# A change to a kernel

A Trainium2 kernel in raw Bass. Each change is traced through the code before it is run; then its result is given, and at the end why.

## The kernel

This version passes the check below. Parts that the changes do not touch are left out, as marked.

~~~python
from contextlib import ExitStack, nullcontext
import concourse.bass as bass
from concourse import mybir
F32 = mybir.dt.float32
F16 = mybir.dt.float16
BF16 = mybir.dt.bfloat16
I32 = mybir.dt.int32
U32 = mybir.dt.uint32
U8 = mybir.dt.uint8
ALU = mybir.AluOpType
ACT = mybir.ActivationFunctionType
AX = mybir.AxisListType
P = 128
EPS = 1e-5
MASKED = -1e30
def perceiver_layer(nc, x, ctx_in, mask, q_w, q_b, k_w, k_b, v_w, v_b, Uq, Vq, bq, Uk, Vk, bk, Uv, Vv, bv,
                    rw1, rb1, rw2, rb2, w1, b1, w2, b2, out):
    B, SQ, D = x.shape
    SK = ctx_in.shape[1]
    XH = 16
    XD = D // XH
    H, DH, R = Uq.shape
    E, _, HID = w1.shape
    DC = D // P
    NT = B * SQ // P
    KT = B * SK // P
    HC = HID // P
    NTOK = B * SQ
# ... lines 29 to 32 left out
    WSCALE = 64.0
# ... lines 34 to 39 left out
    XSCALE = XD ** -0.5
    SSCALE = DH ** -0.5
    VW = XD + 1
    Y_BANK, X_BANK = 4, 5
    es = ExitStack()
    with es:
        def sb(name, shape, dt=F32):
            return es.enter_context(nc.sbuf_tensor(name, shape, dt))
        def sem(name):
            return es.enter_context(nc.semaphore(name))
        xs = sb("xs", [P, NT, D])
        xn = sb("xn", [P, NT, D])
        xnT = sb("xnT", [P, DC, NTOK])
# ... lines 53 to 59 left out
        before = sb("before", [P, P], F16)
# ... lines 61 to 71 left out
        qbias = sb("qbias", [P, DC])
# ... lines 73 to 105 left out
        onehotT = sb("onehotT", [P, 4, NTOK], F16)
        xg = sb("xg", [P, 2, 2, DC, P], F16)
        h32 = sb("h32", [P, 2, 4 * P])
        s_xT = h32[:, :, :].rearrange("p a n -> p (a n)").rearrange("p (t c n) -> p t c n", t=NT, c=DC)
# ... lines 110 to 115 stand in the diff
            return attn.enter_context(nc.sbuf_tensor(name, shape, dt))
        ctx_ring = asb("ctx_ring", [P, 8, NTOK])
        ctx_sb = ctx_ring[:, 0:4].rearrange("p a n -> p (a n)").rearrange("p (g k d) -> p g k d", g=2, d=D)
        ctx_hi, ctx_lo = (ctx_ring[:, 4 + 2 * l:6 + 2 * l].rearrange("p a n -> p (a n)").bitcast(F16).rearrange(
            "p (c g n) -> p c g n", c=DC, g=2) for l in range(2))
        wT = asb("wT", [P, DC, D])
        wkv = asb("wkv", [P, 2, 2, DC, D], F16)
        wraw = asb("wraw", [P, 3, DC, D])
# ... lines 124 to 127 left out
        vb_all = asb("vb_all", [P, D])
        qh = asb("qh", [P, DC, NTOK], F16)
        ql = asb("ql", [P, DC, NTOK], F16)
        KV_ONLY = 4 * (8 * NTOK + DC * D + 3 * DC * D + 3 * DC * P + 6 * DC * R + P + D) + 2 * (4 * DC * D + 2 * DC * NTOK)
# ... lines 132 to 135 left out
        mask_row = asb("mask_row", [P, B * SK], BF16)
# ... lines 137 to 139 left out
        mask_i = prob[0:1].rearrange("p u g k -> p (u g k)").bitcast(I32)
# ... lines 141 to 162 left out
        ps = es.enter_context(nc.psum_tensor("ps", [P, 8, 512], F32))
# ... lines 164 to 189 left out
        in_x, in_brow, in_mask, in_uv, in_misc, in_vb = (
            sem(n) for n in ("in_x", "in_brow", "in_mask", "in_uv", "in_misc", "in_vb"))
        mask_spread = sem("mask_spread")
        qhi_out = sem("qhi_out")
        parity_ready = sem("parity_ready")
        qbias_ready = sem("qbias_ready")
        in_w = [sem(f"in_w{i}") for i in range(3)]
        in_ctx = [sem(f"in_ctx{i}") for i in range(4)]
# ... lines 198 to 205 left out
        xn_ready = sem("xn_ready")
        dve_step = sem("dve_step")
# ... lines 208 to 213 stand in the diff
        q_out = sem("q_out")
        qbd_ready = sem("qbd_ready")
        qbd_hi_ready = sem("qbd_hi_ready")
        ct_done = sem("ct_done")
        ct_hi_d = sem("ct_hi_d")
        ct_out_a = sem("ct_out_a")
# ... lines 220 to 285 left out
        turn_out = sem("turn_out")
        h_done = sem("h_done")
        h_act = sem("h_act")
        h_hi = sem("h_hi")
        h_lo = sem("h_lo")
        y_done = sem("y_done")
        y_act = sem("y_act")
        y_hi = sem("y_hi")
        y_pair = sem("y_pair")
        sum_done = sem("sum_done")
        all_summed = sem("all_summed")
        out_ready = sem("out_ready")
        stored = sem("stored")
# ... lines 299 to 315 left out
        QB, KB, SQB, SKB, RB, EB = 0, DC, 2 * DC, 3 * DC, 4 * DC, 4 * DC + HC
        CONSTS = 20
        @block.sync
        def _(sp):
            ctx_g = ctx_in.rearrange("b (k p) d -> p (b k) d", p=P)
            sp.dma_start(xs[:, :, :], x.rearrange("(t b) s d -> (b s) t d", b=2)).then_inc(in_x, 16)
            for i, w in enumerate((q_w, k_w, v_w)):
                sp.dma_start(wraw[:, i], w.rearrange("(c p) d -> p c d", p=P)).then_inc(in_w[i], 16)
            for n in range(2):
                sp.dma_start(ctx_sb[:, n], ctx_g[:, 4 * n:4 * n + 4]).then_inc(in_ctx[n], 16)
            for a, r in ((q_b, 0), (k_b, DC)):
                sp.dma_start(brow[r:r + DC, :], a.rearrange("(c p) -> c p", p=P)).then_inc(in_brow, 16)
            for a, r in ((bq, SQB), (bk, SKB)):
                sp.dma_start(brow[r:r + DC, :], a.rearrange("(c h) d -> c (h d)", c=DC)).then_inc(in_brow, 16)
            sp.dma_start(brow[RB:RB + HC, :], rb1.rearrange("(c p) -> c p", p=P)).then_inc(in_brow, 16)
            sp.dma_start(brow[EB:EB + E * HC, :], b1.rearrange("e (c p) -> (e c) p", p=P)).then_inc(in_brow, 16)
            sp.dma_start(mask_i[:, :], mask.rearrange("b k -> (b k)").unsqueeze(0)).then_inc(in_mask, 16)
            for i, a in enumerate((Vq, Vk, Vv, Uq, Uk, Uv)):
                sp.dma_start(uv[:, i], a.rearrange("(c h) r d -> (h r) c d", c=DC)).then_inc(in_uv, 16)
            sp.dma_start(vb_all[:, :], v_b.partition_broadcast(P)).then_inc(in_vb, 16)
            sp.dma_start(bv_all[:, :], bv.rearrange("h d -> (h d)").partition_broadcast(P)).then_inc(in_misc, 16)
# ... lines 337 to 348 stand in the diff
                if k == 0:
                    src = rw1.rearrange("(c p) h -> p c h", p=P)
                else:
                    src = (w1, w2)[(k - 1) % 2][(k - 1) // 2].rearrange("(c p) h -> p c h", p=P)
# ... lines 353 to 362 stand in the diff
            def link(ins):
                step[0] += 1
                ins.then_inc(consts, 1)
                pool.wait_ge(consts, step[0])
# ... lines 367 to 404 left out
            def small_context(n):
                pool.wait_ge(ct_hi_d, n + 1)
                pool.wait_ge(ct_out_a, n + 1)
                if n >= 2:
                    pool.wait_ge(v_done, 2 * (n - 1))
                pool.tensor_scalar(ctx_small[:, :, n % 2, :], ctx_hi[:, :, n % 2, :], 1 / WSCALE, 1.0,
                                   ALU.mult, ALU.mult).then_inc(ct_small, 1)
            small_context(0)
            pool.wait_ge(in_uv, 96)
            pool.wait_ge(wt_done, 3)
            for i in range(6):
                pool.tensor_tensor(uvbd[:, i].rearrange("p c (h r) -> p c h r", r=R),
                                   uv[:, i].unsqueeze(2).broadcast_to([P, DC, P // DH, R]),
                                   blockmask[:, :].unsqueeze(1).unsqueeze(3).broadcast_to([P, DC, P // DH, R]),
                                   ALU.mult).then_inc(bd_ready, 1)
# ... lines 420 to 422 left out
            for t in range(NT):
                pool.tensor_tensor(xs[:, t, :], xs[:, t, :], vb_all[:, :], ALU.add).then_inc(vb_added, 1)
            small_context(2)
            small_context(3)
            def high(k):
                pool.wait_ge(in_stage[k % STAGE], 16 * (k // STAGE + 1))
                pool.tensor_scalar(parts(k)[0], stage[:, k % STAGE, :], WSCALE, 1.0, ALU.mult,
                                   ALU.mult).then_inc(split_hi_p, 1)
            def scale(k):
                w = stage[:, k % STAGE, :]
                wait_high_part(pool, k)
                pool.tensor_scalar(w, w, WSCALE, 1.0, ALU.mult, ALU.mult).then_inc(chunk_scaled, 1)
            def low(k):
                hi, lo = parts(k)
                pool.wait_ge(chunk_scaled, LOW_BY_POOL.index(k) + 1)
                pool.tensor_tensor(lo, stage[:, k % STAGE, :], hi, ALU.subtract).then_inc(split_lo_p, 1)
# ... lines 439 to 443 left out
            def add_value_bias(t):
                pool.wait_ge(xn_ready, xn_count(1, t))
                pool.wait_ge(in_misc, 48)
                pool.tensor_tensor(xs[:, t, :], xs[:, t, :], bv_all[:, :], ALU.add).then_inc(bv_added, 1)
# ... lines 448 to 472 left out
            for t in range(NT):
# ... lines 474 to 476 left out
                pool.tensor_tensor(x3p[:, 1, t, :], xn[:, t, :], x3p[:, 0, t, :], ALU.subtract).then_inc(x3p_lo, 1)
# ... lines 478 to 493 left out
            extras = pool.value_load(owner[0:1, EXTRA:], min_val=0, max_val=EXTRA)
# ... lines 495 to 500 stand in the diff
            for i in range(3):
                pe.wait_ge(in_w[i], 16)
                for dc in range(DC):
                    for oc in range(DC):
                        m = pe.transpose(ps[:, i, (dc * DC + oc) * P:(dc * DC + oc + 1) * P],
                                         wraw[:, i, oc, dc * P:(dc + 1) * P], ident[:, :])
                m.then_inc(wt_done, 1)
            for i in range(2):
                for j in range(2):
                    t = 2 * i + j
                    pe.wait_ge(xn_ready, xn_count(0, t))
                    for dc in range(DC):
                        m = pe.transpose(ps[:, 4 + i, (dc * 2 + j) * P:(dc * 2 + j + 1) * P],
                                         xn[:, t, dc * P:(dc + 1) * P], ident[:, :])
                m.then_inc(xt_done, 1)
            def turn_context(n):
                pe.wait_ge(in_ctx[n], 16)
                if n:
                    pe.wait_ge(ct_out_d, n)
                    pe.wait_ge(ct_out_a, n)
# ... lines 521 to 532 stand in the diff
                        m = pe.transpose(ps[:, 6 + k // 4, (k % 4) * P:(k % 4 + 1) * P], uvbd[:, 3 + i, c, :],
                                         ident[:, :])
                m.then_inc(ut_done, 1)
            def compose_uv():
                pe.wait_ge(ut_out, 1)
                for i in range(3):
                    for c in range(DC):
                        k = i * DC + c
# ... lines 541 to 556 stand in the diff
                    pe.wait_ge(mask_ready, 1)
                    pe.wait_ge(mask_spread, 48)
                    pe.wait_ge(qbd_ready, 1)
                    pe.wait_ge(qbd_hi_ready, 1)
                    if u == 0:
                        pe.wait_ge(ct_out_d, 4)
                        pe.wait_ge(ct_out_a, 4)
# ... lines 564 to 569 left out
                for i in range(2):
                    one = slice(rows[i].start, rows[i].start + 1)
                    pe.matmul(ps[:, 2 * (u % 2) + i, :], ones_bf[one, :], mask_row[one, 2 * t * SK:2 * (t + 1) * SK],
                              start=True, stop=False, skip_group_check=True)
                for j in range(2):
                    b = 2 * t + j
                    keys = slice(b * SK, (b + 1) * SK)
                    for lhs, rhs in ((qbd_lo, kT_hi), (qbd_hi, kT_lo), (qbd_hi, kT_hi)):
                        for i in range(2):
                            m = pe.matmul(ps[:, 2 * (u % 2) + i, j * SK:(j + 1) * SK], lhs[rows[i], c, b, :, :],
                                          rhs[rows[i], c, keys], start=False, stop=(j == 1 and rhs is kT_hi and lhs is qbd_hi),
                                          skip_group_check=True)
                m.then_inc(sc_done, 1)
            for n in range(4):
                if n + 1 < 4:
                    turn_context(n + 1)
                pe.wait_ge(ct_out_d, n + 1)
                pe.wait_ge(ct_out_a, n + 1)
# ... lines 588 to 594 stand in the diff
                for oc in range(DC):
                    if n:
                        pe.wait_ge(k_lo_out, DC * (n - 1) + oc + 1)
                    i = 0
                    for dc in range(DC):
                        for wl, c_part in part_pairs:
                            m = pe.matmul(ps[:, 2 + oc, :], wkv[:, wl, 0, dc, oc * P:(oc + 1) * P],
                                          c_part[:, dc, n % 2, :], start=(i == 0), stop=(i == 3 * DC - 1))
                            i += 1
                    m.then_inc(k_done, 1)
# ... lines 605 to 610 stand in the diff
                            for wl, c_part in part_pairs:
                                m = pe.matmul(ps[:, 4 + j, i * D:(i + 1) * D],
                                              c_part[:, dc, n % 2, (2 * j + i) * P:(2 * j + i + 1) * P],
                                              wkv[:, wl, 1, dc, :], start=(k == 0), stop=(k == 3 * DC - 1))
# ... lines 615 to 737 left out
            def keep_warm(bank, n):
                for i in range(n):
                    pe.matmul(ps[:, bank, :].rearrange("p (a n) -> p a n", a=4), ones16[:, :],
                              ident16[:, :].unsqueeze(1).broadcast_to([P, 4, P]), start=True, stop=True,
                              skip_group_check=True)
# ... lines 743 to 824 left out
            def turn(b):
                if b:
                    pe.wait_ge(turn_out, b)
# ... lines 828 to 859 left out
            def output_chunk(b, hc, bank=Y_BANK):
                if hc == 0:
                    wait_high_part(pe, 2 * min(b, E - 1) + 2)
                    wait_low_part(pe, 2 * min(b, E - 1) + 2)
                    if b and bank == Y_BANK:
                        pe.wait_ge(y_pair, b)
                if hc % 4 == 0:
                    pe.wait_ge(h_lo, 2 * b + hc // 4 + 1)
                for hl, wl in ((1, 0), (0, 1), (0, 0)):
                    m = pe.matmul(ps[:, bank, 0:D], hp[:, b % 2, hl, hc, :], weights(expert(b), 2 + wl, hc * D, D),
                                  start=(hc == 0 and hl == 1), stop=(hc == HC - 1 and hl == wl == 0))
                if hc == HC - 1:
                    m.then_inc(y_done, 1)
# ... lines 873 to 875 left out
            def output(b, bank=Y_BANK):
                for hc in range(HC):
                    output_chunk(b, hc, bank)
            def hidden_around_output(b):
                for hc in range(HC + 4):
                    if hc >= 4:
# ... lines 882 to 898 stand in the diff
            turn(0)
            hidden(0)
# ... lines 901 to 905 left out
            def start_sums():
                pe.wait_ge(wet_out, 1)
                for t in range(NT):
                    pe.matmul(ps[:, t // 2, (t % 2) * D:(t % 2 + 1) * D], weT[:, t, :], b2_sb[:, :],
                              start=(t % 2 == 0), stop=False, skip_group_check=True)
            for b in range(E - 1):
# ... lines 912 to 918 left out
                output(b)
                if b == 0:
                    start_sums()
                if b:
                    combine(b - 1)
# ... lines 924 to 930 stand in the diff
                        load_expert(b + 2)
                        gather_and_turn(b + 2)
                        hidden_around_output(b)
                        combine(b - 1)
                        chain(b + 1)
                    with pe.Else():
                        hidden_around_output(b)
                        combine(b - 1)
                        close(b + 1)
                else:
                    hidden_around_output(b)
                    combine(b - 1)
                    close(b + 1)
            with pe.If(extras > 0):
                chain(E - 1)
            with pe.Else():
# ... lines 947 to 952 stand in the diff
            for i in range(2):
                act.wait_ge(xt_done, i + 1)
                act.copy(xnT[:, :, 2 * i * P:(2 * i + 2) * P], ps[:, 4 + i, :].rearrange("p (c n) -> p c n", c=DC)).then_inc(xt_out, 1)
            def split(k):
                act.wait_ge(in_stage[k % STAGE], 16 * (k // STAGE + 1))
                act.mul(parts(k)[0], stage[:, k % STAGE, :], WSCALE).then_inc(split_hi, 1)
            def turned_context(n):
# ... lines 960 to 966 stand in the diff
                    act.wait_ge(pt_done, 2 * (u - 2) + 2)
                for i in range(2):
                    for j in range(2):
                        m = act.activation(prob[:, u % 2, i, j * SK:(j + 1) * SK],
                                           ps[:, 2 * (u % 2) + i, j * SK:(j + 1) * SK],
# ... lines 972 to 977 stand in the diff
                if n == 3:
# ... lines 979 to 985 stand in the diff
                    act.wait_ge(v_done, 2 * n + j + 1)
                    if n == 0:
                        act.wait_ge(consts, 11)
# ... lines 989 to 1000 stand in the diff
                    for h2 in range(2):
                        m = act.mul(qbd_hi[:, :, :, h2, :], qh[:, :, :].rearrange("p c (b q) -> p c b q", b=B),
                                    parity[:, h2:h2 + 1])
                    m.then_inc(qbd_hi_ready, 1)
                if n == 1:
                    act.wait_ge(ut_done, 1)
                    act.copy(uT[:, 0:2], ps[:, 6, :].rearrange("p (i c n) -> p i c n", i=2, c=DC))
                    act.copy(uT[:, 2], ps[:, 7, 0:DC * P].rearrange("p (c n) -> p c n", c=DC)).then_inc(ut_out, 1)
            def probs_turned(u):
# ... lines 1010 to 1012 left out
                act.copy(pT[:, u % 2, 0], ps[:, 4, :].rearrange("p (k q) -> p k q", k=4)).then_inc(pt_out_a, 1)
            def x1_turned(t):
                act.wait_ge(x2t_done, t + 1)
                act.copy(s_xT[:, t], ps[:, 2 * t, 0:D].rearrange("p (c n) -> p c n", c=DC)).then_inc(x2t_out, 1)
            def queries_keys_values(t):
                act.wait_ge(sq_done, t + 1)
                for dst, first, at in ((s_q, SQB, 0), (s_k, SKB, D)):
                    for c in range(DC):
                        m = act.activation(dst[:, t, c, :], ps[:, 2 * t + 1, at + c * P:at + (c + 1) * P], ACT.Identity,
                                           bias=biasT[:, first + c:first + c + 1])
                m.then_inc(sq_out, 1)
                act.wait_ge(skv_done, t + 1)
                act.copy(s_v[:, t, :, 0:DH], ps[:, 2 * t, D:2 * D].rearrange("p (h d) -> p h d", d=DH)).then_inc(skv_out, 1)
# ... lines 1026 to 1028 left out
            def self_probs(t):
                act.wait_ge(spt_done, t + 1)
                act.copy(s_pT[:, t], ps[:, 2 * t, :].rearrange("p (g q) -> p g q", g=4)).then_inc(spt_out, 1)
            def x2_turned(t):
                act.wait_ge(xn_ready, xn_count(2, t))
                act.wait_ge(x3t_done, t + 1)
                act.copy(x3T[:, 0, :, t * P:(t + 1) * P], ps[:, 2 * t, 0:D].rearrange("p (c n) -> p c n", c=DC)).then_inc(x3t_hi_out, 1)
                act.copy(x3p[:, 0, t, :], xn[:, t, :]).then_inc(x3p_hi, 1)
# ... lines 1037 to 1060 left out
            def router_silu(hc):
# ... lines 1062 to 1064 left out
                act.activation(r32[:, hc % 2, :], ps[:, hc % 3, 0:TAIL * P], ACT.Silu,
                               bias=biasT[:, RB + hc:RB + hc + 1], scale=1 / WSCALE).then_inc(r1_act, 1)
# ... lines 1067 to 1071 left out
            for half in range(2):
                act.wait_ge(r1_done, HC + half + 1)
                for i in range(4):
                    hc = 4 * half + i
                    m = act.activation(h32[:, half, i * P:(i + 1) * P], ps[:, (3, 5)[half], i * P:(i + 1) * P],
                                       ACT.Silu, bias=biasT[:, RB + hc:RB + hc + 1], scale=1 / WSCALE)
# ... lines 1078 to 1082 left out
            def gathered(b):
# ... lines 1084 to 1086 left out
                act.copy(xg[:, b % 2], ps[:, 5, :].rearrange("p (l c n) -> p l c n", l=2, c=DC)).then_inc(xg_out, 1)
            def hidden(b):
                if b >= E:
                    expert = act.value_load(owner[0:1, b - E:b - E + 1], min_val=0, max_val=E - 1)
                for half in range(2):
                    act.wait_ge(h_done, 2 * b + half + 1)
                    for i in range(4):
                        biases = biasT[:, EB:EB + E * HC].rearrange("p (e c) -> p e c", c=HC)[:, :, 4 * half + i]
                        bias = biases[:, b:b + 1] if b < E else biases[:, bass.ds(expert, 1)]
# ... lines 1096 to 1105 stand in the diff
            gathered(1)
            split(9)
            hidden(0)
            for b in range(E - 1):
# ... lines 1110 to 1121 left out
                output(b)
# ... lines 1123 to 1130 left out
            def chain(b):
                if b + 2 < NBLK:
                    with act.If(extras > b + 2 - E):
                        gathered(b + 2)
                        hidden(b + 1)
                        output(b)
                        chain(b + 1)
# ... lines 1138 to 1152 stand in the diff
            def link(ins):
                step[0] += 1
                ins.then_inc(dve_step, 1)
                dve.wait_ge(dve_step, step[0])
            def norm_stats(n, t):
                link(dve.bn_stats(stats[:, n, t, :], xs[:, t, :]))
                link(dve.bn_aggr(mv[:, n, t, :], stats[:, n, t, :]))
                dve.tensor_scalar(vareps[:, n, t:t + 1], mv[:, n, t, 1:2], EPS, None, ALU.add).then_inc(var_ready, 1)
            def norm_apply(n, t):
                dve.wait_ge(rstd_ready, xn_count(n, t))
                dve.tensor_scalar(xn[:, t, :], xs[:, t, :], mv[:, n, t, 0:1], rstd[:, n, t:t + 1],
                                  ALU.subtract, ALU.mult).then_inc(xn_ready, 1)
            dve.wait_ge(in_x, 16)
            for t in range(NT):
# ... lines 1167 to 1198 stand in the diff
            def split(k):
                wait_high_part(dve, k)
                hi, lo = parts(k)
                dve.scalar_tensor_tensor(out=lo, in0=stage[:, k % STAGE, :], scalar=WSCALE, in1=hi,
                                         op0=ALU.mult, op1=ALU.subtract).then_inc(split_lo_d, 1)
# ... lines 1204 to 1209 left out
            for n in range(4):
# ... lines 1211 to 1214 left out
                for oc in range(DC):
                    dve.wait_ge(k_hi_out, DC * n + oc + 1)
                    dve.scalar_tensor_tensor(out=kT_lo[:, oc, n * 512:(n + 1) * 512], in0=ps[:, 2 + oc, :],
                                             scalar=biasT[:, KB + oc:KB + oc + 1],
# ... lines 1219 to 1229 stand in the diff
                    for h2 in range(2):
                        m = dve.tensor_scalar(qbd_lo[:, :, :, h2, :], ql[:, :, :].rearrange("p c (b q) -> p c b q", b=B),
                                              parity[:, h2:h2 + 1], None, ALU.mult)
# ... lines 1233 to 1238 left out
            def add_heads(o, recip, width, n, t, ready):
                link(dve.reciprocal(recip, o[:, :, width]))
                link(dve.tensor_tensor(o[:, :, 0:width], o[:, :, 0:width],
                                       recip.unsqueeze(2).broadcast_to([P, D // width, width]), ALU.mult))
                stream = xs[:, t, :].rearrange("p (h d) -> p h d", d=width)
                dve.tensor_tensor(stream, o[:, :, 0:width], stream, ALU.add).then_inc(ready, 1)
# ... lines 1245 to 1251 left out
            def self_centre(t):
# ... lines 1253 to 1255 left out
                dve.tensor_tensor(s_sc[:, t].rearrange("p (b k) q -> p b k q", b=2), s,
                                  s_max[:, t, :].rearrange("p (b k) -> p b k", b=2).unsqueeze(3).broadcast_to(
                                      [P, 2, 4, SQ]), ALU.subtract).then_inc(ssub_ready, 1)
# ... lines 1259 to 1263 left out
            def x2_low(t):
                dve.wait_ge(x3t_hi_out, t + 1)
                dve.tensor_tensor(x3T[:, 1, :, t * P:(t + 1) * P], ps[:, 2 * t, 0:D].rearrange("p (c n) -> p c n", c=DC),
                                  x3T[:, 0, :, t * P:(t + 1) * P], ALU.subtract).then_inc(x3t_lo_out, 1)
            def rw2_pair():
                dve.wait_ge(in_rw2, 16)
                dve.tensor_scalar(rw2p[:, 0], rw2_sb[:, :, :], WSCALE, None, ALU.mult).then_inc(rw2_ready, 1)
                dve.wait_ge(rw2_ready, 1)
                dve.scalar_tensor_tensor(out=rw2p[:, 1], in0=rw2_sb[:, :, :], scalar=WSCALE, in1=rw2p[:, 0],
                                         op0=ALU.mult, op1=ALU.subtract).then_inc(rw2_ready, 1)
# ... lines 1274 to 1296 left out
            def router_pair(hc):
# ... lines 1298 to 1300 left out
                dve.tensor_tensor(rh[:, 1, hc, 0:TAIL * P], r32[:, hc % 2, :], rh[:, 0, hc, 0:TAIL * P],
                                  ALU.subtract).then_inc(r1_lo, 1)
# ... lines 1303 to 1316 left out
            for half in range(2):
# ... lines 1318 to 1322 left out
                dve.tensor_tensor(rh[:, 1, hcs, TAIL * P:], src, rh[:, 0, hcs, TAIL * P:], ALU.subtract).then_inc(r1_lo, 1)
# ... lines 1324 to 1330 left out
            dve.tensor_tensor(gap[:, :], top[:, :, 0], top[:, :, 1], ALU.subtract).then_inc(gap_ready, 1)
# ... lines 1332 to 1339 left out
            dve.tensor_tensor(picked[:, :, :], pick[:, 0], pick[:, 1], ALU.add).then_inc(picked_ready, 1)
            dve.tensor_copy(ps[:, 7, 0:P], places[:, :]).then_inc(places_ready, 1)
            dve.wait_ge(rank_done, 1)
            dve.scalar_tensor_tensor(out=place[:, :, :], in0=ps[:, 5, 0:NT * E].rearrange("p (t e) -> p t e", t=NT),
                                     scalar=1.0, in1=picked[:, :, :], op0=ALU.add, op1=ALU.mult).then_inc(place_ready, 1)
# ... lines 1345 to 1364 left out
            def place_extras():
# ... lines 1366 to 1380 left out
                dve.tensor_tensor(extra_sb[:, :, :],
                                  slot[:, :, :].rearrange("p k t -> p (k t)").unsqueeze(2).broadcast_to(
                                      [P, 2 * NT, EXTRA]),
                                  extra_base[:, :].unsqueeze(1).broadcast_to([P, 2 * NT, EXTRA]), ALU.subtract).then_inc(extra_copied, 1)
# ... lines 1385 to 1387 left out
                dve.scalar_tensor_tensor(out=extra_in[:, :, :], in0=extra_at[:, 0:NT, :], scalar=float(P),
                                         in1=extra_sb[:, 0:NT, :], op0=ALU.is_le, op1=ALU.mult)
                link(dve.scalar_tensor_tensor(out=extra_sb[:, NT:, :], in0=extra_at[:, NT:, :], scalar=float(P),
                                              in1=extra_sb[:, NT:, :], op0=ALU.is_le, op1=ALU.mult))
                link(dve.tensor_tensor(extra_place[:, :, :], extra_in[:, :, :], extra_sb[:, NT:, :], ALU.add))
            def turned(b):
                dve.wait_ge(turn_done, b + 1)
                if b >= 4:
                    dve.wait_ge(sum_done, b - 3)
                dve.tensor_copy(onehotT[:, b % 4, :], ps[:, 6, 0:2 * P].bitcast(F16))
                dve.tensor_reduce(wslot[:, b:b + 1], ps[:, 6, 2 * P:2 * P + 2], AX.X, ALU.add).then_inc(turn_out, 1)
            def hidden(b):
                for half in range(2):
                    dve.wait_ge(h_act, 2 * b + half + 1)
                    if b >= 2:
                        dve.wait_ge(y_done, b - 1)
                    src = ps[:, 2 + half, :].rearrange("p (c n) -> p c n", c=4)
                    dve.tensor_copy(hp[:, b % 2, 0, 4 * half:4 * half + 4, :], src).then_inc(h_hi, 1)
# ... lines 1406 to 1418 stand in the diff
            one_hot(0)
            one_hot(1)
            dve.wait_ge(th_ready, 1)
            dve.tensor_scalar(p1[:, :], th[:, :], 0.5, 0.5, ALU.mult, ALU.add)
            link(dve.tensor_scalar(p2[:, :], th[:, :], -0.5, 0.5, ALU.mult, ALU.add))
            dve.tensor_tensor(we1[:, :, :], pick[:, 0], p1[:, :].unsqueeze(2).broadcast_to([P, NT, E]), ALU.mult)
            link(dve.tensor_tensor(we2[:, :, :], pick[:, 1], p2[:, :].unsqueeze(2).broadcast_to([P, NT, E]), ALU.mult))
            link(dve.tensor_tensor(we[:, :, :], we1[:, :, :], we2[:, :, :], ALU.add))
            dve.tensor_copy(wep[:, :, :, 0], we[:, :, :]).then_inc(we_ready, 1)
            dve.wait_ge(we_ready, 1)
            dve.tensor_tensor(wep[:, :, :, 1], we[:, :, :], wep[:, :, :, 0], ALU.subtract).then_inc(we_ready, 1)
# ... lines 1430 to 1454 left out
            def chain(b):
                if b + 2 < NBLK:
                    with dve.If(extras > b + 2 - E):
# ... lines 1458 to 1462 left out
                        output(b)
                        chain(b + 1)
# ... lines 1465 to 1483 stand in the diff
        "L0_ffn_rb2", "L0_ffn_w1", "L0_ffn_b1", "L0_ffn_w2", "L0_ffn_b2"]
_OUT = ((8, 64, 256), "float32")
# ... lines 1486 to 1500 left out
~~~

## The check

Each version is built for the chip and then run in the instruction-level simulator with its race detector on. The run must end, and the outputs must be finite and agree with the reference within bounds. A version can fail by a data race, a semaphore race, a deadlock, NaN or inf, wrong values, a read of memory that it has not written, or a refusal by the build. The simulator fills memory that was never written with NaN and refuses most reads of bytes that still belong to an earlier tile.

## Change 1, to the kernel above

~~~diff
--- before.py
+++ after.py
@@ -110,6 +110,7 @@
         hp = sb("hp", [P, 2, 2, HC, P], F16)
         rw1p = hp[:, :, :, :, :].rearrange("p a l c n -> p (a l c n)").rearrange("p (l c n) -> p l c n", l=2, c=DC)
         wslot = sb("wslot", [P, NBLK])
+        last_weight = sb("last_weight", [P, 1])
         yp = sb("yp", [P, 2, 2, D], F16)
         attn = es.enter_context(ExitStack())
         def asb(name, shape, dt=F32):
@@ -208,6 +209,7 @@
         mask_ready = sem("mask_ready")
         wt_done = sem("wt_done")
         wt_out = sem("wt_out")
+        wq_out = sem("wq_out")
         xt_done = sem("xt_done")
         xt_out = sem("xt_out")
         q_done = sem("q_done")
@@ -337,12 +339,12 @@
             sp.dma_start(rb2_all[:, :], rb2.partition_broadcast(P)).then_inc(in_misc, 16)
             sp.dma_start(b2_sb[:, :], b2).then_inc(in_misc, 16)
             sp.dma_start(rw2_sb[:, :, :], rw2.rearrange("(c p) e -> p c e", p=P)).then_inc(in_rw2, 16)
+            for n in range(2, 4):
+                sp.wait_ge(ct_done, 2 * (n - 1))
+                sp.dma_start(ctx_sb[:, n % 2], ctx_g[:, 4 * n:4 * n + 4]).then_inc(in_ctx[n], 16)
             sp.wait_ge(mask_ready, 1)
             for i in range(1, 4):
                 sp.dma_start(mask_row[32 * i:32 * i + 1, :], mask_row[0:1, :]).then_inc(mask_spread, 16)
-            for n in range(2, 4):
-                sp.wait_ge(ct_done, 2 * (n - 1))
-                sp.dma_start(ctx_sb[:, n % 2], ctx_g[:, 4 * n:4 * n + 4]).then_inc(in_ctx[n], 16)
             for k in range(NCHUNK):
                 if k >= STAGE:
                     wait_low_part(sp, k - STAGE)
@@ -353,10 +355,10 @@
                 sp.dma_start(stage[:, k % STAGE, :].rearrange("p (c h) -> p c h", c=src.shape[1]),
                              src).then_inc(in_stage[k % STAGE], 16)
             out_v = out.rearrange("(t b) s d -> (b s) t d", b=2)
-            for t in range(NT):
-                sp.wait_ge(out_ready, t + 1)
-                sp.dma_start(out_v[:, t], xn[:, t]).then_inc(stored, 16)
-            sp.wait_ge(stored, 16 * NT)
+            for h in range(NT // 2):
+                sp.wait_ge(out_ready, h + 1)
+                sp.dma_start(out_v[:, 2 * h:2 * h + 2], xn[:, 2 * h:2 * h + 2]).then_inc(stored, 16)
+            sp.wait_ge(stored, 16 * (NT // 2))
         @block.gpsimd
         def _(pool):
             step = [0]
@@ -495,6 +497,8 @@
             for b in range(E, NBLK):
                 with pool.If(extras > b - E):
                     copy_first(b)
+        def context_bank(n, j):
+            return j if n else 6 + j
         @block.tensor
         def _(pe):
             pe.wait_ge(consts, 2)
@@ -521,12 +525,11 @@
                 for j in range(2):
                     for i in range(2):
                         for dc in range(DC):
-                            m = pe.transpose(ps[:, j, (dc * 2 + i) * P:(dc * 2 + i + 1) * P],
+                            m = pe.transpose(ps[:, context_bank(n, j), (dc * 2 + i) * P:(dc * 2 + i + 1) * P],
                                              ctx_sb[:, n % 2, 2 * j + i, dc * P:(dc + 1) * P], ident[:, :])
                     m.then_inc(ct_done, 1)
             def turn_u():
                 pe.wait_ge(bd_ready, 6)
-                pe.wait_ge(q_out, DC)
                 for i in range(3):
                     for c in range(DC):
                         k = i * DC + c
@@ -541,16 +544,17 @@
                         m = pe.matmul(ps[:, 6 + k // 4, (k % 4) * P:(k % 4 + 1) * P], uvbd[:, i, c, :], uT[:, i, c, :],
                                       start=True, stop=True)
                 m.then_inc(m_done, 1)
-            pe.wait_ge(wt_out, 3)
             turn_context(0)
             pe.wait_ge(in_brow, 96)
             pe.transpose(ps[:, 3, 0:NB], brow[:, :], ident[0:NB, 0:NB]).then_inc(wt_done, 1)
+            pe.wait_ge(wq_out, 1)
             pe.wait_ge(xt_out, 2)
             for oc in range(DC):
                 for dc in range(DC):
-                    m = pe.matmul(ps[:, 6 + oc, :], wT[:, dc, oc * P:(oc + 1) * P], xnT[:, dc, :],
+                    m = pe.matmul(ps[:, 4 + oc, :], wT[:, dc, oc * P:(oc + 1) * P], xnT[:, dc, :],
                                   start=(dc == 0), stop=(dc == DC - 1))
                 m.then_inc(q_done, 1)
+            pe.wait_ge(wt_out, 2)
             def scores(u):
                 t, c, pp = u // 4, u // 2 % 2, u % 2
                 if u < 2:
@@ -588,7 +592,7 @@
                 pe.wait_ge(ct_small, n + 1)
                 if n == 0:
                     pe.wait_ge(wkv_ready, 1)
-                    pe.wait_ge(wt_out, 4)
+                    pe.wait_ge(wt_out, 3)
                 if n == 3:
                     scores(0)
                 part_pairs = ((0, ctx_lo), (1, ctx_small), (0, ctx_hi))
@@ -605,6 +609,8 @@
                 for j in range(2):
                     if n:
                         pe.wait_ge(v_out, 2 * (n - 1) + j + 1)
+                    else:
+                        pe.wait_ge(q_out, j + 1)
                     for i in range(2):
                         k = 0
                         for dc in range(DC):
@@ -882,17 +888,23 @@
                         output_chunk(b, hc - 4)
                     if hc < HC:
                         hidden_chunk(b + 1, hc)
-            def combine(b, last=False):
+            def combine(b):
                 pe.wait_ge(y_pair, b + 1)
                 for t in range(NT):
                     for l in (1, 0):
                         m = pe.matmul(ps[:, t // 2, (t % 2) * D:(t % 2 + 1) * D], onehotT[:, b % 4, t * P:(t + 1) * P],
                                       yp[:, b % 2, l, :], start=False, stop=False,
                                       skip_group_check=True)
-                    if last and t % 2:
-                        m.then_inc(all_summed, 1)
-                if not last:
-                    m.then_inc(sum_done, 1)
+                m.then_inc(sum_done, 1)
+            def combine_last(b):
+                for l, made in ((0, y_hi), (1, y_pair)):
+                    pe.wait_ge(made, b + 1)
+                    for t in range(NT):
+                        m = pe.matmul(ps[:, t // 2, (t % 2) * D:(t % 2 + 1) * D], onehotT[:, b % 4, t * P:(t + 1) * P],
+                                      yp[:, b % 2, l, :], start=False, stop=False,
+                                      skip_group_check=True)
+                        if l and t % 2:
+                            m.then_inc(all_summed, 1)
             gather(0)
             keep_warm(1, 3)
             gather(1)
@@ -924,7 +936,7 @@
             def close(b):
                 output(b, X_BANK)
                 combine(b - 1)
-                combine(b, last=True)
+                combine_last(b)
             def chain(b):
                 if b + 2 < NBLK:
                     with pe.If(extras > b + 2 - E):
@@ -947,6 +959,8 @@
                 close(E - 1)
         @block.scalar
         def _(act):
+            act.wait_ge(wt_done, 1)
+            act.mul(wT[:, :, :], ps[:, 0, :].rearrange("p (c n) -> p c n", c=DC), XSCALE).then_inc(wq_out, 1)
             for i in range(2):
                 act.wait_ge(wt_done, i + 2)
                 act.copy(wkv[:, 0, i], ps[:, i + 1, :].rearrange("p (c n) -> p c n", c=DC)).then_inc(wkv_hi_out, 1)
@@ -960,7 +974,7 @@
                 act.wait_ge(ct_done, 2 * n + 2)
                 if n >= 2:
                     act.wait_ge(v_done, 2 * (n - 1))
-                act.copy(ctx_hi[:, :, n % 2, 2 * P:4 * P], ps[:, 1, :].rearrange("p (c n) -> p c n", c=DC)).then_inc(ct_out_a, 1)
+                act.copy(ctx_hi[:, :, n % 2, 2 * P:4 * P], ps[:, context_bank(n, 1), :].rearrange("p (c n) -> p c n", c=DC)).then_inc(ct_out_a, 1)
             def exps(u):
                 act.wait_ge(max_ready, u + 1)
                 if u >= 2:
@@ -972,6 +986,11 @@
                                            ACT.Exp, bias=nmax[:, u, 2 * i + j:2 * i + j + 1])
                     m.then_inc(exp_ready, 1)
             turned_context(0)
+            for oc in range(DC):
+                act.wait_ge(q_done, oc + 1)
+                act.wait_ge(qbias_ready, 1)
+                act.activation(qh[:, oc, :], ps[:, 4 + oc, :], ACT.Identity,
+                               bias=qbias[:, oc:oc + 1]).then_inc(qhi_out, 1)
             for n in range(4):
                 if n + 1 < 4:
                     turned_context(n + 1)
@@ -979,7 +998,7 @@
                     exps(0)
                 for oc in range(DC):
                     act.wait_ge(k_done, DC * n + oc + 1)
-                    act.wait_ge(wt_out, 4)
+                    act.wait_ge(wt_out, 3)
                     act.activation(kT_hi[:, oc, n * 512:(n + 1) * 512], ps[:, 2 + oc, :], ACT.Identity,
                                    bias=biasT[:, KB + oc:KB + oc + 1]).then_inc(k_hi_out, 1)
                 for j in range(2):
@@ -989,12 +1008,6 @@
                     t = 4 * n + 2 * j
                     act.copy(v_sb[:, t:t + 2, :, 0:XD],
                              ps[:, 4 + j, :].rearrange("p (t h d) -> p t h d", t=2, d=XD)).then_inc(v_out, 1)
-                if n == 0:
-                    for oc in range(DC):
-                        act.wait_ge(q_done, oc + 1)
-                        act.wait_ge(qbias_ready, 1)
-                        act.activation(qh[:, oc, :], ps[:, 6 + oc, :], ACT.Identity,
-                                       bias=qbias[:, oc:oc + 1]).then_inc(qhi_out, 1)
                 if n == 1:
                     act.wait_ge(qhi_out, DC)
                     act.wait_ge(parity_ready, 1)
@@ -1096,10 +1109,10 @@
                         piece = ps[:, 2 + half, i * P:(i + 1) * P]
                         m = act.activation(piece, piece, ACT.Silu, bias=bias, scale=1 / WSCALE)
                     m.then_inc(h_act, 1)
-            def output(b, bank=Y_BANK):
+            def output(b):
                 act.wait_ge(y_done, b + 1)
                 act.wait_ge(turn_out, b + 1)
-                act.mul(ps[:, bank, 0:D], ps[:, bank, 0:D], wslot[:, b:b + 1]).then_inc(y_act, 1)
+                act.mul(ps[:, Y_BANK, 0:D], ps[:, Y_BANK, 0:D], wslot[:, b:b + 1]).then_inc(y_act, 1)
             def used(b):
                 return act.If(extras > b - E) if b >= E else nullcontext()
             gathered(0)
@@ -1138,15 +1151,11 @@
                     with act.Else():
                         hidden(b + 1)
                         output(b)
-                        output(b + 1, X_BANK)
                 else:
                     hidden(b + 1)
                     output(b)
-                    output(b + 1, X_BANK)
             with act.If(extras > 0):
                 chain(E - 1)
-            with act.Else():
-                output(E - 1, X_BANK)
         @block.vector
         def _(dve):
             step = [0]
@@ -1167,32 +1176,35 @@
                 norm_stats(0, t)
             for t in range(NT):
                 norm_apply(0, t)
-            dve.wait_ge(wt_done, 1)
-            dve.tensor_scalar(wT[:, :, :], ps[:, 0, :].rearrange("p (c n) -> p c n", c=DC), XSCALE, None,
-                              ALU.mult).then_inc(wt_out, 1)
             for i in range(2):
                 dve.wait_ge(wkv_hi_out, i + 1)
                 dve.tensor_tensor(wkv_rest[:, i], ps[:, i + 1, :].rearrange("p (c n) -> p c n", c=DC), wkv[:, 0, i],
                                   ALU.subtract).then_inc(wt_out, 1)
-            dve.wait_ge(wt_out, 3)
+            dve.wait_ge(wt_out, 2)
             dve.tensor_scalar(wkv[:, 1], wkv_rest[:, :, :, :], WSCALE, None, ALU.mult).then_inc(wkv_ready, 1)
             def turned_context(n):
                 dve.wait_ge(ct_done, 2 * n + 1)
                 if n >= 2:
                     dve.wait_ge(v_done, 2 * (n - 1))
-                dve.tensor_copy(ctx_hi[:, :, n % 2, 0:2 * P], ps[:, 0, :].rearrange("p (c n) -> p c n", c=DC)).then_inc(ct_hi_d, 1)
+                dve.tensor_copy(ctx_hi[:, :, n % 2, 0:2 * P],
+                                ps[:, context_bank(n, 0), :].rearrange("p (c n) -> p c n", c=DC)).then_inc(ct_hi_d, 1)
                 for j, done in ((0, ct_hi_d), (1, ct_out_a)):
                     dve.wait_ge(done, n + 1)
                     cols = slice(2 * j * P, 2 * (j + 1) * P)
-                    m = dve.tensor_tensor(ctx_lo[:, :, n % 2, cols], ps[:, j, :].rearrange("p (c n) -> p c n", c=DC),
+                    m = dve.tensor_tensor(ctx_lo[:, :, n % 2, cols],
+                                          ps[:, context_bank(n, j), :].rearrange("p (c n) -> p c n", c=DC),
                                           ctx_hi[:, :, n % 2, cols], ALU.subtract)
                 m.then_inc(ct_out_d, 1)
             turned_context(0)
             dve.wait_ge(wt_done, 4)
             dve.tensor_scalar(qbias[:, :], ps[:, 3, QB:QB + DC], XSCALE, None, ALU.mult).then_inc(qbias_ready, 1)
             dve.tensor_copy(biasT[:, :], ps[:, 3, 0:NB]).then_inc(wt_out, 1)
-            dve.wait_ge(in_mask, 16)
-            dve.tensor_scalar(mask_row[0:1, :], mask_i[:, :], 0.0, MASKED, ALU.is_gt, ALU.mult).then_inc(mask_ready, 1)
+            for oc in range(DC):
+                dve.wait_ge(qhi_out, oc + 1)
+                if oc == 0:
+                    dve.wait_ge(qbias_ready, 1)
+                dve.scalar_tensor_tensor(out=ql[:, oc, :], in0=ps[:, 4 + oc, :], scalar=qbias[:, oc:oc + 1],
+                                         in1=qh[:, oc, :], op0=ALU.add, op1=ALU.subtract).then_inc(q_out, 1)
             dve.wait_ge(consts, 7)
             dve.tensor_reduce(parity[:, :], headmask[:, :].rearrange("p (a h) -> p h a", h=2), AX.X,
                               ALU.add).then_inc(parity_ready, 1)
@@ -1219,11 +1231,9 @@
                                              in1=kT_hi[:, oc, n * 512:(n + 1) * 512],
                                              op0=ALU.add, op1=ALU.subtract).then_inc(k_lo_out, 1)
                 if n == 0:
-                    dve.wait_ge(qbias_ready, 1)
-                    for oc in range(DC):
-                        dve.wait_ge(qhi_out, oc + 1)
-                        dve.scalar_tensor_tensor(out=ql[:, oc, :], in0=ps[:, 6 + oc, :], scalar=qbias[:, oc:oc + 1],
-                                                 in1=qh[:, oc, :], op0=ALU.add, op1=ALU.subtract).then_inc(q_out, 1)
+                    dve.wait_ge(in_mask, 16)
+                    dve.tensor_scalar(mask_row[0:1, :], mask_i[:, :], 0.0, MASKED, ALU.is_gt,
+                                      ALU.mult).then_inc(mask_ready, 1)
                 if n == 1:
                     dve.wait_ge(q_out, DC)
                     dve.wait_ge(parity_ready, 1)
@@ -1406,13 +1416,24 @@
                     dve.wait_ge(h_hi, 2 * b + half + 1)
                     dve.tensor_tensor(hp[:, b % 2, 1, 4 * half:4 * half + 4, :], src,
                                       hp[:, b % 2, 0, 4 * half:4 * half + 4, :], ALU.subtract).then_inc(h_lo, 1)
-            def output(b, bank=Y_BANK):
+            def output(b):
                 dve.wait_ge(y_act, b + 1)
                 if b >= 2:
                     dve.wait_ge(sum_done, b - 1)
-                dve.tensor_scalar(yp[:, b % 2, 0, :], ps[:, bank, 0:D], 1 / WSCALE, None, ALU.mult).then_inc(y_hi, 1)
+                dve.tensor_scalar(yp[:, b % 2, 0, :], ps[:, Y_BANK, 0:D], 1 / WSCALE, None, ALU.mult).then_inc(y_hi, 1)
                 dve.wait_ge(y_hi, b + 1)
-                dve.scalar_tensor_tensor(out=yp[:, b % 2, 1, :], in0=ps[:, bank, 0:D], scalar=1 / WSCALE,
+                dve.scalar_tensor_tensor(out=yp[:, b % 2, 1, :], in0=ps[:, Y_BANK, 0:D], scalar=1 / WSCALE,
+                                         in1=yp[:, b % 2, 0, :], op0=ALU.mult, op1=ALU.subtract).then_inc(y_pair, 1)
+            def last_output(b):
+                dve.wait_ge(turn_out, b + 1)
+                link(dve.tensor_scalar(last_weight[:, :], wslot[:, b:b + 1], 1 / WSCALE, None, ALU.mult))
+                dve.wait_ge(y_done, b + 1)
+                if b >= 2:
+                    dve.wait_ge(sum_done, b - 1)
+                dve.tensor_scalar(yp[:, b % 2, 0, :], ps[:, X_BANK, 0:D], last_weight[:, 0:1], None,
+                                  ALU.mult).then_inc(y_hi, 1)
+                dve.wait_ge(y_hi, b + 1)
+                dve.scalar_tensor_tensor(out=yp[:, b % 2, 1, :], in0=ps[:, X_BANK, 0:D], scalar=last_weight[:, 0:1],
                                          in1=yp[:, b % 2, 0, :], op0=ALU.mult, op1=ALU.subtract).then_inc(y_pair, 1)
             def used(b):
                 return dve.If(extras > b - E) if b >= E else nullcontext()
@@ -1465,19 +1486,19 @@
                     with dve.Else():
                         hidden(b + 1)
                         output(b)
-                        output(b + 1, X_BANK)
+                        last_output(b + 1)
                 else:
                     hidden(b + 1)
                     output(b)
-                    output(b + 1, X_BANK)
+                    last_output(b + 1)
             with dve.If(extras > 0):
                 chain(E - 1)
             with dve.Else():
-                output(E - 1, X_BANK)
-            for t in range(NT):
-                dve.wait_ge(all_summed, t // 2 + 1)
-                dve.tensor_tensor(xn[:, t, :], ps[:, t // 2, (t % 2) * D:(t % 2 + 1) * D], xs[:, t, :],
-                                  ALU.add).then_inc(out_ready, 1)
+                last_output(E - 1)
+            for h in range(NT // 2):
+                dve.wait_ge(all_summed, h + 1)
+                dve.tensor_tensor(xn[:, 2 * h:2 * h + 2, :], ps[:, h, :].rearrange("p (t d) -> p t d", t=2),
+                                  xs[:, 2 * h:2 * h + 2, :], ALU.add).then_inc(out_ready, 1)
 _INS = ["x", "ctx_1024", "mask_BxS2_ik0", "L0_xattn_q_w", "L0_xattn_q_b", "L0_xattn_k_w", "L0_xattn_k_b",
         "L0_xattn_v_w", "L0_xattn_v_b", "L0_attn_Uq", "L0_attn_Vq", "L0_attn_bq", "L0_attn_Uk", "L0_attn_Vk",
         "L0_attn_bk", "L0_attn_Uv", "L0_attn_Vv", "L0_attn_bv", "L0_ffn_rw1", "L0_ffn_rb1", "L0_ffn_rw2",
~~~

### Trace

1. Hunks in order.
- Adds SBUF `last_weight` [P,1] and semaphore `wq_out`.
- SP queue: the context loads n=2,3 move ahead of the mask spread, and the output store becomes two halves.
- `context_bank`: banks 6,7 for n=0, otherwise 0,1.
- PE: `turn_u` loses its wait on `q_out`; the query product moves to banks 4,5; the waits on `wt_out` drop by one; the n=0 value product waits on `q_out`.
- PE: `combine_last` waits on `y_hi`, then on `y_pair`.
- ACT: scales `wT`, makes `qh` before the n loop, and no longer scales the last block.
- DVE: drops the `wT` work, does `ql` early and the mask late, gains `last_output`, and adds the final sums by halves.

2. Banks 0 to 2 at the start. Can `turn_context(1)` overwrite weights still being read? PE passes `pe.wait_ge(wq_out, 1)` (ACT has read bank 0) and `pe.wait_ge(wt_out, 2)` before it. The second follows both `wkv_rest` reads of banks 1 and 2, and each of those waited for `wkv_hi_out`, ACT's copy of the same bank. All reads are finished first.

3. Banks 6,7. Context 0 goes there with no earlier printed user. ACT copies bank 7 (`ct_out_a` 1). DVE reads bank 6, then reads bank 7 only after `dve.wait_ge(done, n + 1)` on `ct_out_a`. The call site of `turn_u` is not printed. The n=0 trip begins with `turn_context(1)`, which waits for `ct_out_d` 1 and `ct_out_a` 1, so a call inside that loop finds banks 6,7 drained. The removed `q_out` wait guarded queries that no longer live there.

4. Banks 4,5. `xnT` copies leave them by `xt_out` 2, which PE awaits before the query product. `qh` reads bank 4+oc after `q_done`; `ql` reads it after `qhi_out`. Value product j at n=0 waits for `q_out` j+1, and `ql` for oc=j makes that increment. ACT on bank 5 beside DVE on bank 4 is no conflict, since the Trainium skill's PSUM page states the collision per bank and quadrant.

5. Counts of `wt_out`: now two `wkv_rest` increments and `biasT`, three in all. The key product's wait of 3 also covers bank 3, where `brow` was turned. The waits of 4 that are printed became 3. Unprinted lines are not judged.

6. Does the start-up order close a cycle? ACT runs `wq_out`, `wkv_hi_out`, `xt_out`, `turned_context(0)`, `qh`. PE needs `wq_out` and `xt_out`, which precede ACT's wait on `ct_done` 2, and PE issues `turn_context(0)` before both waits. DVE's `ql` needs `qhi_out`, whose needs are `q_done` and `qbias_ready`; DVE made the latter earlier. No cycle appears.

7. Mask. SP waits for `ct_done` 2 and 4 before the mask spread. Context 1 is loaded early, so `turn_context(1)` gives 4 without any mask. DVE makes `mask_ready` after the n=0 keys; `scores(0)` needs it only at n=3. `mask_i` lies in `prob`, whose `exps` write follows scores that waited for `mask_ready`, so the later read still precedes it.

8. `combine_last`. Part 0 of `yp` follows `y_hi` b+1 and part 1 follows `y_pair` b+1. `all_summed` rises at t=1 and t=3 of the second pass, twice, matching h=0,1. Two `out_ready` increments match SP, and two stores give 32, which SP awaits.

9. `last_output` operands. `last_weight` is a [P,1] fp32 scalar written before use; bank 5 is one PSUM input beside SBUF `yp`. `y_act` is skipped only for the last block, and the DVE waits on it for earlier blocks still find their ACT increments.

10. The new `link` call. `link` does `step[0] += 1`, `ins.then_inc(dve_step, 1)`, `dve.wait_ge(dve_step, step[0])`. `step[0]` counts in Python as the code is emitted; `dve_step` counts at run time. The question is whether every emitted link also executes. `last_output` is emitted in `with dve.Else():` after the recursive `chain(b + 1)`, in the recursion's bottom `else:`, and in the outer `with dve.Else(): last_output(E - 1)`. These are mutually exclusive run-time branches.

11. Numbers. Let S be `step[0]` before the outer `If`, with `dve_step` at S if all earlier links ran. The recursion emits its bottom first: that link waits for S+1. Each enclosing `Else` then waits for S+2, S+3 and so on. The outer `Else` comes last. In the smallest case the bottom is reached directly from `chain(E - 1)`: its link waits for S+1 and the outer one for S+2. With `extras` = 0 only the outer branch runs; its instruction raises `dve_step` to S+1 and the wait asks S+2. With a middle value of `extras`, a middle `Else` runs, again one increment against a wait of S+2 or more. Only the deepest branch, the maximum of `extras`, matches.

12. Could something else supply the missing increments? The only printed increment of `dve_step` is inside `link`, and DVE itself is stopped at the wait. The old `output(b + 1, X_BANK)` held no `link`: its waits used b+1, which agrees with the blocks actually run. Lines 1430 to 1454 and 1458 to 1462 are not printed; no printed line resets `step` or the semaphore between branches.

13. What follows the stop: `last_output` never writes `yp` for the last block, so `y_hi` stays short, PE blocks in `combine_last` at `pe.wait_ge(made, b + 1)`, `all_summed` never rises, and SP waits for `out_ready` without end. No bad data is stored before that.

14. Weighing: the rearranged banks and moved query work are closed by the lines quoted. The static step count inside exclusive branches hangs DVE on every schedule unless `extras` equals its maximum, which the drawn routing is unlikely to reach. The values of E and EXTRA are not printed, which leaves a small remainder. The forecast is a hang at the link in `last_output`.

Verdict before the run: it deadlocks (chance of passing: 6 in 100).

### Result

The version deadlocked.

~~~text
DeadlockException: Deadlock detected!
simulate(): machine quiescent with 21 timeline(s) still parked — deadlock:
  Core 0: DVE waits for an instruction of its own.
  The program has branches, so an instruction said to be still to come may never run.
  Core 0: DVE is stuck at I-7871 (EventSemaphore, just before kernel.py:1433): dve_step (Sem128) is 67 and must be >= 70. DVE I-7893 (TensorScalarPtr, kernel.py:1429) would add 1, but comes 13 instructions after this wait, on the same engine; 3 more instructions would add to it.
  C
~~~

## Trying a fix

Steps 10 to 12 found it. `link` in `last_output` raised `dve_step` to 67, but its wait asks 70: three counted increments never ran. I-7893 belongs to another emission. The message is cut after "C". A repair can use a count independent of the untaken branches.

~~~diff
--- before.py
+++ after.py
@@ -211,4 +211,5 @@
         wt_out = sem("wt_out")
         wq_out = sem("wq_out")
+        last_scaled = sem("last_scaled")
         xt_done = sem("xt_done")
         xt_out = sem("xt_out")
@@ -1427,5 +1428,6 @@
             def last_output(b):
                 dve.wait_ge(turn_out, b + 1)
-                link(dve.tensor_scalar(last_weight[:, :], wslot[:, b:b + 1], 1 / WSCALE, None, ALU.mult))
+                dve.tensor_scalar(last_weight[:, :], wslot[:, b:b + 1], 1 / WSCALE, None, ALU.mult).then_inc(last_scaled, 1)
+                dve.wait_ge(last_scaled, 1)
                 dve.wait_ge(y_done, b + 1)
                 if b >= 2:
~~~

Exactly one `last_output` runs, so `last_scaled` goes from 0 to 1 and its wait of 1 suits every branch, while still ordering the write of `last_weight` before its reads. `step` stays as the earlier links left it. The risks are one more semaphore and a fault in the tail, which the stop hid: `combine_last` or the stores by halves. Their printed counts agree, so a pass is likely. Chance of passing: 90 in 100.

The patched version passed the check.

The check now ends without deadlock, race or wrong values, which confirms the patch as a cure: one increment meets a wait of 1 in whichever branch runs. Nothing of the change is given up, and the order between write and reads stays. The run took the drawn input's branch only; the other branches rest on the printed code. The bank and query moves were not tested alone, and the patched version was not run on a chip.

## Why change 1 failed

The deciding rule comes from the code and is confirmed by the message: a wait target counted at emission can be met only if every counted increment runs on the path taken, or another increment makes up for each one that does not. Before the change, `output(b + 1, X_BANK)` was safe in the same branches because its waits used the block number, which agrees with the blocks that run.

On a chip the same wait could not be met; the Trainium skill's hang page lists unsatisfiable semaphore waits as a cause of hangs. Chip run: not run.

The trace in hindsight. The forecast of a deadlock was right, and by the true cause. Steps 10 and 11 decided it, and they hold. I-7893 is a later emission of the same link, so the branch that ran was not the outer `Else`, and the stop is step 11's middle case. If S is 66, which is likely but not certain since some link calls are not printed, the value reached is S+1 and the wait asks S+4. Step 14's remark that the routing is unlikely to reach the maximum of `extras` was a guess; the result settles it for this input. Step 12 set aside unprinted lines, and the message shows that nothing supplied the missing increments. Step 3 left the `turn_u` call unseen, and step 5 the unprinted waits. The patched version's pass is consistent with the bank, query and mask steps, under the simulator only.

To carry over. When a helper that counts waits in Python is called inside run-time `If`/`Else` branches, compare the emitted count with the increments that run on each path. A wait whose target includes increments of skipped branches cannot be met unless something else adds them.
